# Layer norm, then per-head linear attention plus ReLU feed-forward, with residual

A Trainium2 kernel in raw Bass, and a series of changes to it. Each change is traced through the code, then its result is given.

The kernel handles 8 batches as two halves of 512 tokens each, with a written-out opening, a loop over the batches and a written-out end on every engine. The sync engine moves data, the vector and scalar engines normalise and split fp32 operands into a high and a low float32r part, GpSimd does further subtractions and additions, and in `product` the tensor engine forms each product from three matmuls. The first 256 columns of `w1` are summed on the tensor engine into `w1_sum`, and both the scalar engine (`w1_hi`) and the vector engine (`w1_lo`) read that sum. All ordering between engines is by counted semaphores such as `w1_hi_ready` and `w1_ready`.

## The inputs

The reference program's inputs, by name, type and shape:

~~~text
L0_attn_x: float32 [8, 1024, 256]
L0_attn_qkv_w: float32 [256, 768]
L0_attn_qkv_b: float32 [768]
L0_attn_proj_w: float32 [256, 256]
L0_attn_proj_b: float32 [256]
L0_ffn_W1: float32 [256, 1024]
L0_ffn_b1: float32 [1024]
L0_ffn_W2: float32 [1024, 256]
L0_ffn_b2: float32 [256]
~~~

## The kernel

This version passes the check below. Parts that the changes do not touch are left out, as marked.

~~~python
from contextlib import ExitStack
import numpy as np
import concourse.bass as bass
import concourse.mybir as mybir
F32, F32R = mybir.dt.float32, mybir.dt.float32r
ACT = mybir.ActivationFunctionType
ALU = mybir.AluOpType
AXIS = mybir.AxisListType
P = 128
BATCHES, TOKENS, C = 8, 1024, 256
HEADS = 16
D = C // HEADS
INTER = 1024
HALF = TOKENS // 2
TILES = HALF // P
PAIR = 2
PAIRS = TILES // PAIR
KC = C // P
JC = INTER // P
LN_EPS = 1e-5
NORM_EPS = 1e-12
RING = 4
PARTS = JC // 2
AHEAD = 2
BLOCK = 32
GROUPS = P // BLOCK
MOVES = GROUPS * GROUPS
def build(nc, x, qkv_w, qkv_b, proj_w, proj_b, w1, b1, w2, b2, out):
    x_halves = x.rearrange("b (u a p e) c -> (b u) p a (e c)", u=2, a=PAIRS, e=PAIR)
    out_halves = out.rearrange("b (u a p e) c -> (b u) p a (e c)", u=2, a=PAIRS, e=PAIR)
    x_blocked = x.rearrange("b (u f j) (q c) -> (b u) q j f c", u=2, j=BLOCK, q=GROUPS)
    out_blocked = out.rearrange("b (u f j) (q c) -> (b u) q j f c", u=2, j=BLOCK, q=GROUPS)
    ctx = ExitStack()
    with ctx:
        def sb(name, shape, dtype=F32):
            return ctx.enter_context(nc.sbuf_tensor(name, shape, dtype))
        def bank(name):
            return ctx.enter_context(nc.psum_tensor(name, [P, 512], F32))
        def sem(name):
            return ctx.enter_context(nc.semaphore(name))
        w1_hi, w1_lo = (sb(f"w1_{n}", [P, KC, INTER], F32R) for n in ("hi", "lo"))
        w2_hi, w2_lo = (sb(f"w2_{n}", [P, JC, KC, P], F32R) for n in ("hi", "lo"))
        wqk_hi, wqk_lo = (sb(f"wqk_{n}", [P, KC, 2 * C], F32R) for n in ("hi", "lo"))
# ... lines 44 to 109 left out
        kv_raw = kv_bank[:].rearrange("p (g w n) -> p g w n", g=KC, w=2)
        x_loaded = [sem(f"x_loaded{u}") for u in range(2)]
        x_first_loaded = sem("x_first_loaded")
        y_loaded = [sem(f"y_loaded{u}") for u in range(2)]
        w1_loaded = [sem(f"w1_loaded{part}") for part in range(PARTS)]
        w2_loaded = [sem(f"w2_loaded{n}") for n in range(3)]
        wqk_loaded, wvp_loaded = sem("wqk_loaded"), sem("wvp_loaded")
        rows_loaded, bias_o_loaded, bias_T_loaded = sem("rows_loaded"), sem("bias_o_loaded"), sem("bias_T_loaded")
        stored = [sem(f"stored{u}") for u in range(2)]
        const_set, ln_eps_set = sem("const_set"), sem("ln_eps_set")
        bias_out_ready, bias_T_ready = sem("bias_out_ready"), sem("bias_T_ready")
        second_raise_copied, w1_second_raised = sem("second_raise_copied"), sem("w1_second_raised")
        w1_raise_ready, qkv_raise_ready = sem("w1_raise_ready"), sem("qkv_raise_ready")
        qkv_rows_loaded = sem("qkv_rows_loaded")
        signs_set, warm_set, raise_rows_cleared = sem("signs_set"), sem("warm_set"), sem("raise_rows_cleared")
        w1_summed, w1_raised, w1_hi_ready, w1_ready = (sem(f"w1_{n}") for n in ("summed", "raised", "hi_ready", "lo_ready"))
        w1_first_hi_ready = sem("w1_first_hi_ready")
        wqk_raised, wqk_hi_ready, wqk_ready = (sem(f"wqk_{n}") for n in ("raised", "hi_ready", "lo_ready"))
        wv_raised = sem("wv_raised")
        w2_hi_ready, w2_ready = sem("w2_hi_ready"), sem("w2_ready")
        wvp_hi_ready, wvp_ready = sem("wvp_hi_ready"), sem("wvp_ready")
        ln_parts_done, ln_sums_done, ln_terms_done = (sem(f"ln_{n}_done") for n in ("parts", "sums", "terms"))
        ln_v_done, ln_y0_done, ln_e1_done, ln_e2_done, ln_rstd_done = (
            sem(f"ln_{n}_done") for n in ("v", "y0", "e1", "e2", "rstd"))
        ln_offset_done, xn_spread = sem("ln_offset_done"), sem("xn_spread")
        xn_done, xn_hi_done, xn_split_done = sem("xn_done"), sem("xn_hi_done"), sem("xn_split_done")
        xn_pair_spread = sem("xn_pair_spread")
        xT_pair_ready, xT_pair_hi_done, xT_pair_lo_done = (sem(f"xT_pair_{n}") for n in ("ready", "hi_done", "lo_done"))
        last_y_set = sem("last_y_set")
        x_transposed, x_moved, xT_ready = sem("x_transposed"), sem("x_moved"), sem("xT_ready")
        xT_hi_done, xT_lo_done = sem("xT_hi_done"), sem("xT_lo_done")
        qk_ready, qk_copied, qk_sq_done, qk_ss_done = (sem(f"qk_{n}") for n in ("ready", "copied", "sq_done", "ss_done"))
        qk_v_done, qk_y0_done, qk_e1_done, qk_e2_done, qk_rn_done = (
            sem(f"qk_{n}_done") for n in ("v", "y0", "e1", "e2", "rn"))
# ... lines 144 to 157 left out
        def wait(eng, semaphore, count):
            if not (isinstance(count, int) and count <= 0):
                eng.wait_ge(semaphore, count)
        def is_first(s):
            return isinstance(s, int) and s == 0
        def is_second(s):
            return isinstance(s, int) and s == 1
        def is_third(s):
            return isinstance(s, int) and s == 2
        def xn_of(s):
            return xn_first[:] if is_second(s) else y_sb[:, 0] if is_third(s) else xn[:]
        def by_tile(columns):
            return columns.rearrange("f (a p b) -> f a b p", a=PAIRS, b=PAIR)
        def in_pairs(columns):
            return columns.rearrange("f (a b p) -> f a b p", a=PAIRS, b=PAIR)
        def by_pair(tiles):
            return tiles.rearrange("p (a e) c -> p a (e c)", a=PAIRS)
        def by_block(rows):
            return rows.rearrange("p t c -> p (t c)").rearrange("p (f c) -> p f c", c=KC * BLOCK)
        def chunk_columns(j):
            return (slice(None), slice(None), slice(j * P, (j + 1) * P))
        def pair_tokens(a):
            return slice(a * PAIR * P, (a + 1) * PAIR * P)
        def part_columns(part):
            return (slice(None), slice(None), slice(part * 2 * P, (part + 1) * 2 * P))
        def by_chunk(columns):
            return columns.rearrange("p j (m k) -> p j k m", k=KC)
        def part_rows(part):
            return (slice(None), slice(part * 2, (part + 1) * 2))
        def all_batches(eng, opening, half, end, written_out=1):
            opening()
            half(0, 1, 1, False)
            end(0, False)
            with eng.Fori(1, BATCHES - written_out) as b:
                half(b, 2 * b, 0, False)
                half(b, 2 * b + 1, 1, False)
                end(b, False)
            for b in range(BATCHES - written_out, BATCHES):
                half(b, 2 * b, 0, b == BATCHES - 1)
                half(b, 2 * b + 1, 1, b == BATCHES - 1)
                end(b, b == BATCHES - 1)
        block = ctx.enter_context(nc.Block())
        @block.sync
        def _(sp):
            for n, loaded in enumerate((x_first_loaded, x_loaded[0])):
                sp.dma_start(x_sb[:, 0, 2 * n:2 * n + 2, :].rearrange("p e c -> p (e c)"), x_halves[0][:, n]).then_inc(loaded, 16)
            w1_by_chunk = w1.rearrange("(k p) n -> p k n", p=P)
            for part in range(PARTS):
                cols = part_columns(part)
                sp.dma_start(w1_raw[cols], w1_by_chunk[cols]).then_inc(w1_loaded[part], 16)
            w2_by_chunk = w2.rearrange("(j p) n -> p j n", p=P)
            sp.dma_start(w2_raw[:, 0:2], w2_by_chunk[:, 0:2]).then_inc(w2_loaded[0], 16)
            sp.dma_start(wqk_raw, qkv_w[:, 0:2 * C].rearrange("(k p) n -> p k n", p=P)).then_inc(wqk_loaded, 16)
            sp.dma_start(qkv_raise, qkv_b.partition_broadcast(P)).then_inc(qkv_rows_loaded, 16)
            sp.dma_start(qkv_first, qkv_w[0:1, :].rearrange("o n -> (o n)").partition_broadcast(P)).then_inc(qkv_rows_loaded, 16)
            sp.dma_start(w2_raw[:, 2:4], w2_by_chunk[:, 2:4]).then_inc(w2_loaded[1], 16)
            sp.dma_start(by_pair(x_sb[:, 1]), x_halves[1]).then_inc(x_loaded[1], 16)
            sp.dma_start(w2_raw[:, 4:JC], w2_by_chunk[:, 4:JC]).then_inc(w2_loaded[2], 16)
            def load_x(s, u):
                wait(sp, xn_spread if is_third(s) else xn_done, s - 1)
                sp.dma_start(by_pair(x_sb[:, u]), x_halves[s]).then_inc(x_loaded[u], 16)
            def load_y(b, u, last):
                wait(sp, stored[u], 16 * GROUPS * b)
                if last and u == 1:
                    sp.dma_start(by_pair(y_sb[:, 1]), x_halves[2 * b + 1]).then_inc(y_loaded[1], 16)
                    return
                for q in range(GROUPS):
                    rows = slice(q * BLOCK, (q + 1) * BLOCK)
                    sp.dma_start(by_block(y_sb[rows, u]), x_blocked[2 * b + u][q]).then_inc(y_loaded[u], 16)
            def store_y(b, u):
                wait(sp, y_done, TILES * (2 * b + u + 1))
                for q in range(GROUPS):
                    rows = slice(q * BLOCK, (q + 1) * BLOCK)
                    sp.dma_start(out_blocked[2 * b + u][q], by_block(y_sb[rows, u])).then_inc(stored[u], 16)
            def move(blocks, to, moved):
                by_row = blocks.rearrange("p j k a c b -> p j (k a) (c b)")
                to_pairs = to.rearrange("f k (a n) -> f (k a) n", a=PAIRS)
                run = BLOCK * PAIR
                for g in range(GROUPS):
                    for j in range(GROUPS):
                        sp.dma_start(to_pairs[j * BLOCK:(j + 1) * BLOCK, :, g * run:(g + 1) * run],
                                     by_row[g * BLOCK:(g + 1) * BLOCK, j]).then_inc(moved, 16)
            def move_q(s, u):
                wait(sp, q_transposed, s + 1)
                if u == 0:
                    wait(sp, y_done, TILES * (s - 1))
                move(q_blocks, q_raw[u], q_moved)
            def move_x(s):
                wait(sp, x_transposed, s - 1)
                move(x_blocks, xT_raw[:], x_moved)
# ... lines 248 to 254 left out
            load_x(3, 1)
            def opening():
                load_x(4, 0)
                move_x(2)
                move_q(0, 0)
            def half(b, s, u, last):
                move_q(s, u)
                if not last:
                    if not isinstance(b, int) or b < BATCHES - 2:
                        load_x(s + 4, u)
                    move_x(s + 2)
                if u == 0:
                    for stored_half in range(2):
                        store_y(b - 1, stored_half)
                if u == (0 if last else 1):
                    if isinstance(b, int) and b == 0:
                        sp.wait_ge(x_transposed, 1)
                        sp.wait_ge(xn_split_done, 3 * TILES)
                    for loaded_half in range(2):
                        load_y(b, loaded_half, last)
            def end(b, last):
                if not last:
                    return
                rows = out_halves[2 * b + 1]
                sp.wait_ge(last_o_done, 1)
                sp.dma_start(rows[:, 0], y_sb[:, 1, 0:2, :].rearrange("p e c -> p (e c)")).then_inc(stored[1], 16)
                for e in range(PAIR):
                    sp.wait_ge(last_o_done, 2 + e)
                    sp.dma_start(rows[:, 1, e * C:(e + 1) * C], y_sb[:, 1, 2 + e, :]).then_inc(stored[1], 16)
            all_batches(sp, opening, half, end, 2)
            sp.wait_ge(stored[0], 16 * GROUPS * BATCHES)
            sp.wait_ge(stored[1], 16 * (GROUPS * (BATCHES - 1) + 3))
        @block.gpsimd
        def _(pool):
            def split_xn(s, u):
                wait(pool, g_done, s - 1)
                wait(pool, xn_hi_done, s + 1)
                for t in range(TILES):
                    if t:
                        wait(pool, xn_split_done, TILES * s + t)
                    nc.gpsimd.tensor_tensor(xn_lo[:, u, t, :], xn_of(s)[:, t, :], xn_hi[:, u, t, :].bitcast(F32),
                                            ALU.subtract).then_inc(xn_split_done, 1)
            def add_last_bias(b):
                pool.wait_ge(y_loaded[1], 16 * (GROUPS * b + 1))
                nc.gpsimd.tensor_tensor(y_sb[:, 1], y_sb[:, 1],
                                        bias_out[:].unsqueeze(1).to_broadcast([P, TILES, C]),
                                        ALU.add).then_inc(last_y_set, 1)
            def add_rows(b, u):
                wait(pool, y_loaded[u], 16 * GROUPS * (b + 1))
                wait(pool, yT_spread, KC * (2 * b + u + 1))
                for t in range(TILES):
# ... lines 306 to 309 left out
            def w2_low(part):
                rows = part_rows(part)
                pool.wait_ge(w2_hi_ready, part + 1)
                nc.gpsimd.tensor_tensor(w2_lo[rows], by_chunk(w2_raw[rows]), w2_hi[rows].bitcast(F32),
                                        ALU.subtract).then_inc(w2_ready, 1)
            def less_first(cols):
                nc.gpsimd.tensor_tensor(qkv_raise[:, cols], qkv_raise[:, cols], qkv_first[:, cols],
                                        ALU.subtract).then_inc(qkv_raise_ready, 1)
# ... lines 318 to 331 left out
            for g in range(KC):
# ... lines 333 to 338 left out
                nc.gpsimd.affine_select(out=part, in_=part, compare_op=ALU.is_ge, fill=0.0, base=D - 1,
                                        pattern=[[D, heads_of_chunk], [0, D]],
                                        channel_multiplier=-1).then_inc(const_set, 1)
            def opening():
                second = part_columns(1)
                pool.wait_ge(second_raise_copied, 1)
                pool.wait_ge(w1_loaded[1], 16)
                pool.wait_ge(xn_spread, 1)
                nc.gpsimd.tensor_tensor(w1_raw[second], w1_raw[second],
                                        second_raise.unsqueeze(1).to_broadcast([P, KC, 2 * P]), ALU.add).then_inc(w1_second_raised, 1)
                pool.wait_ge(w1_ready, 4)
                w2_low(0)
                pool.wait_ge(qkv_rows_loaded, 32)
# ... lines 352 to 377 left out
                nc.gpsimd.tensor_tensor(proj_lo[:], proj_raw, proj_hi[:].bitcast(F32),
                                        ALU.subtract).then_inc(wvp_ready, 1)
            def half(b, s, u, last):
                if not last:
                    split_xn(s + 2, u)
                elif u == 0:
                    pool.wait_ge(bias_out_ready, 1)
                    add_last_bias(b)
            def end(b, last):
                if not last:
                    add_rows(b, 0)
                    add_rows(b, 1)
            all_batches(pool, opening, half, end)
        @block.scalar
        def _(act):
            def copy(to, what):
                return nc.scalar.activation(to, what, ACT.Copy)
            def ln_root(s):
                if isinstance(s, int):
                    wait(act, ln_terms_done, s + 1)
                    wait(act, ln_sums_done, s + 1)
                    nc.scalar.activation(ln_y0[:], ln_moments[:, :, 1], ACT.Abs_reciprocal_sqrt, bias=ln_eps[:]).then_inc(ln_y0_done, 1)
                    return
                wait(act, ln_v_done, s + 1)
                nc.scalar.activation(ln_y0[:], ln_v[:], ACT.Abs_reciprocal_sqrt).then_inc(ln_y0_done, 1)
            def normalise(s, u):
                wait(act, ln_offset_done, s)
                if is_third(s):
                    act.wait_ge(w1_ready, JC)
                elif isinstance(s, int) and s == 3:
                    act.wait_ge(xT_ready, KC)
# ... lines 409 to 419 left out
            def raise_first():
                act.wait_ge(xn_spread, 1)
                act.wait_ge(xT_pair_ready, KC)
                act.wait_ge(xT_ready, KC)
                nc.scalar.activation(xn[:, :, 0:1], xn[:, :, 0:1], ACT.Identity, bias=1.0).then_inc(xn_done, 1)
            def xn_high(s, u):
                wait(act, xn_done, s + 1)
                wait(act, g_done, s - 1)
                copy(xn_hi[:, u], xn_of(s)).then_inc(xn_hi_done, 1)
            def xT_high_pair(a, k):
                if a == 0:
                    act.wait_ge(xT_pair_ready, k + 1)
                else:
                    act.wait_ge(xT_ready, k + 1)
                to, transposed = xT_hi[:, 0, k, pair_tokens(a)], pair_banks[a][k][:, 0:PAIR * P]
                if k == 0:
                    done = nc.scalar.activation(to, transposed, ACT.Identity, bias=ident[:, 0:1])
                else:
                    done = copy(to, transposed)
                done.then_inc(xT_pair_hi_done if a == 0 else xT_hi_done, 1)
            def xT_high_first(s, u, k):
                wait(act, xT_ready, KC * s + k + 1)
                copy(xT_hi[:, u, k, :], first_banks[u][k][:]).then_inc(xT_hi_done, 1)
            def xT_high(s, u):
                wait(act, x_moved, 16 * MOVES * (s - 1))
                for k in range(KC):
                    copy(in_pairs(xT_hi[:, u, k, :]), by_tile(xT_raw[:, k, :])).then_inc(xT_hi_done, 1)
            def qk_out(s, u, t):
                wait(act, qk_ready, TILES * s + t + 1)
                wait(act, qk_ss_done, TILES * s + t - 1)
                nc.scalar.activation(qk_sq[:, t % 2, :], v_bank[t % 2][:], ACT.Square).then_inc(qk_sq_done, 1)
                if t == 0:
# ... lines 452 to 455 left out
                    elif is_second(s):
                        act.wait_ge(w2_ready, PARTS)
                copy(qk[u][:, t, :], v_bank[t % 2][:]).then_inc(qk_copied, 1)
            def qk_root(s):
                wait(act, qk_v_done, s + 1)
                nc.scalar.activation(qk_y0[:], qk_v[:], ACT.Abs_reciprocal_sqrt).then_inc(qk_y0_done, 1)
            def k_high(s, u):
                wait(act, k_done, s + 1)
                wait(act, g_done, s)
                copy(k_hi, qk[u][:, :, C:2 * C]).then_inc(k_hi_done, 1)
            def h_high(s, j):
                wait(act, h_ready, JC * s + j + 1)
                nc.scalar.activation(h_hi[:, j % RING, :], w_bank[j % 2][:], ACT.Relu).then_inc(h_done, 1)
            def qT_high(s, u):
                wait(act, q_moved, 16 * MOVES * (s + 1))
                for k in range(KC):
                    copy(in_pairs(qT_hi[:, u, k, :]), by_tile(q_raw[u][:, k, :])).then_inc(qT_hi_done, 1)
            def yT_out(b, u, k):
                if u == 0:
                    wait(act, y_ready, KC * b + k + 1)
                else:
                    wait(act, o_ready, 2 * KC * b + KC + k + 1)
                wait(act, yT_spread, KC * (2 * b + u - 2) + k + 1)
                nc.scalar.activation(by_tile(yT[u][:, k, :]), in_pairs(o_bank[k][:]), ACT.Identity,
                                     bias=bias_T[:, k:k + 1]).then_inc(yT_copied, 1)
            def g_high(b):
                wait(act, g_done, 2 * b + 2)
                for k in range(KC):
                    copy(g_hi[:, k, :], g_banks[k][:, 0:C]).then_inc(g_hi_done, 1)
            def m_high(b):
                wait(act, m_ready, b + 1)
                copy(m_hi[:], by_chunk(g_bank[:].rearrange("p (g n) -> p g n", g=KC))).then_inc(m_hi_done, 1)
            def w1_high(part):
                cols = part_columns(part)
                if part == 1:
                    act.wait_ge(w1_second_raised, 1)
                    raised_part = w1_raw[cols]
                else:
                    act.wait_ge(w1_raised, part - 1)
                    raised_part = w1_raw[cols]
                copy(w1_hi[cols], raised_part).then_inc(w1_hi_ready, 1)
            def w1_high_chunk(j, ready):
                act.wait_ge(w1_summed, 1)
                if j:
                    act.wait_ge(w1_ready, j)
                chunk = chunk_columns(j)
                copy(w1_hi[chunk], w1_sum[:].rearrange("p (k n) -> p k n", k=KC)[chunk]).then_inc(ready, 1)
            def w2_high(part):
                rows = part_rows(part)
                act.wait_ge(w2_loaded[min(part, 2)], 16)
                copy(w2_hi[rows], by_chunk(w2_raw[rows])).then_inc(w2_hi_ready, 1)
            for row, of_w1 in enumerate((b1.rearrange("(o n) -> o n", o=1), w1[0:1, :])):
                act.dma_start(raise_rows[raise_row + row:raise_row + row + 1, :], of_w1).then_inc(rows_loaded, 16)
            act.wait_ge(const_set, 2)
            nc.scalar.activation(unread[:], positive[:], ACT.Abs_reciprocal_sqrt)
            act.wait_ge(ln_eps_set, 1)
            act.wait_ge(const_set, 4)
            ln_root(0)
            act.wait_ge(w1_raise_ready, 1)
            copy(second_raise, w1_raise[1]).then_inc(second_raise_copied, 1)
            w1_high_chunk(0, w1_first_hi_ready)
            xT_high_pair(0, 0)
            xT_high_pair(0, 1)
            xT_high_pair(1, 0)
            xT_high_pair(1, 1)
            w1_high_chunk(1, w1_hi_ready)
            w1_high(1)
            w2_high(0)
            h_high(0, 0)
            raise_first()
            def opening():
                h_high(0, 1)
                h_high(0, 2)
                w1_high(2)
                w2_high(1)
                w1_high(3)
                h_high(0, 3)
                act.wait_ge(wqk_raised, 1)
                copy(wqk_hi[:], wqk_raw).then_inc(wqk_hi_ready, 1)
                h_high(0, 4)
                ln_root(1)
# ... lines 537 to 566 left out
                h_high(1, 2)
            def half(b, s, u, last):
                ahead = not (last and u == 1)
                if not is_second(s):
# ... lines 571 to 618 left out
                if not last and not is_second(s):
                    xT_high(s + 2, u)
            def end(b, last):
                if isinstance(b, int) and b == 0:
                    act.wait_ge(wvp_ready, 2)
                if not last:
                    yT_out(b, 1, 0)
                    yT_out(b, 1, 1)
                    if isinstance(b, int) and b == 0:
                        xT_high(3, 1)
                    return
                act.wait_ge(y_done, TILES * 2 * b + 1)
                for q in range(GROUPS):
                    rows = slice(q * BLOCK, (q + 1) * BLOCK)
                    act.dma_start(out_blocked[2 * b][q], by_block(y_sb[rows, 0])).then_inc(stored[0], 16)
            all_batches(act, opening, half, end)
        @block.vector
        def _(dve):
            def less(to, whole, high):
                return nc.vector.tensor_tensor(to, whole, high.bitcast(F32), ALU.subtract)
# ... lines 639 to 646 left out
            def variance(s, b, u):
                row_stats(s, b, u)
                moments(s)
            def row_stats(s, b, u):
# ... lines 651 to 653 left out
                else:
                    wait(dve, x_loaded[u], 16 * (b + 1))
                for t in range(TILES):
                    if first and t == TILES // 2:
                        wait(dve, x_loaded[0], 16)
                    done = nc.vector.bn_stats(ln_parts[:, t, :], x_sb[:, u, t, :])
                done.then_inc(ln_parts_done, 1)
            def moments(s):
                wait(dve, ln_parts_done, s + 1)
                if isinstance(s, int):
                    for t in range(TILES):
                        done = nc.vector.bn_aggr(ln_moments[:, t, :], ln_parts[:, t, :])
                        if t >= TILES - 2:
                            done.then_inc(ln_terms_done if t < TILES - 1 else ln_sums_done, 1)
                    wait(dve, ln_terms_done, s + 1)
                    wait(dve, ln_sums_done, s + 1)
# ... lines 670 to 684 left out
            def spread(s):
                wait(dve, xn_spread if is_second(s) else xn_done, s)
                refine(s, ln_v[:], ln_y0[:], ln_e[:], ln_rstd[:],
                      ln_y0_done, ln_e1_done, ln_e2_done, ln_rstd_done)
                nc.vector.scalar_tensor_tensor(ln_offset[:], ln_mean, -1.0, ln_rstd[:], ALU.mult,
                                               ALU.mult).then_inc(ln_offset_done, 1)
            def normalise_first():
                refine(0, ln_v[:], ln_y0[:], ln_e[:], ln_rstd[:],
                      ln_y0_done, ln_e1_done, ln_e2_done, ln_rstd_done)
                for a in range(PAIRS):
                    for t in range(a * PAIR, (a + 1) * PAIR):
                        done = nc.vector.tensor_scalar(xn[:, t, :], x_sb[:, 0, t, :], ln_mean[:, t:t + 1],
                                                       ln_rstd[:, t:t + 1], ALU.subtract, ALU.mult)
                    done.then_inc(xn_pair_spread if a == 0 else xn_spread, 1)
            def raised(weights, by):
                return nc.vector.tensor_tensor(weights, weights, by.unsqueeze(1).to_broadcast(list(weights.shape)), ALU.add)
            def raise_w1(part):
                dve.wait_ge(w1_raise_ready, part)
                dve.wait_ge(w1_loaded[part], 16)
                raised(w1_raw[part_columns(part)], w1_raise[part]).then_inc(w1_raised, 1)
            def w1_low(part):
                cols = part_columns(part)
                dve.wait_ge(w1_hi_ready, part + 1)
                less(w1_lo[cols], w1_raw[cols], w1_hi[cols]).then_inc(w1_ready, 2)
            def w1_low_chunk(j):
                cols = chunk_columns(j)
                dve.wait_ge(w1_first_hi_ready if j == 0 else w1_hi_ready, 1)
                less(w1_lo[cols], w1_sum[:].rearrange("p (k n) -> p k n", k=KC)[cols], w1_hi[cols]).then_inc(w1_ready, 1)
            def transpose_blocks(to, token_major, done):
                for a in range(PAIRS):
                    pair = token_major[:, a * PAIR:(a + 1) * PAIR, :].rearrange("p b (k j c) -> p b k j c", k=KC, c=BLOCK)
                    last = nc.vector.transpose(to[:, :, :, a].rearrange("p j k c b -> p b k j c"), pair)
                last.then_inc(done, 1)
            def transpose_x(s):
                wait(dve, xn_done, s + 1)
                wait(dve, x_moved, 16 * MOVES * (s - 2))
                transpose_blocks(x_blocks, xn_of(s), x_transposed)
            def transpose_q(s, u):
                wait(dve, q_done, s + 1)
                wait(dve, q_moved, 16 * MOVES * s)
                transpose_blocks(q_blocks, qk[u][:, :, 0:C], q_transposed)
            def xT_low_pair(a, k):
                dve.wait_ge(xT_pair_hi_done if a == 0 else xT_hi_done, k + 1)
                to, high = (t[:, 0, k, pair_tokens(a)] for t in (xT_lo, xT_hi))
                transposed = pair_banks[a][k][:, 0:PAIR * P]
                if k == 0:
                    done = nc.vector.scalar_tensor_tensor(to, transposed, ident[:, 0:1], high.bitcast(F32), ALU.add, ALU.subtract)
                else:
                    done = less(to, transposed, high)
                done.then_inc(xT_pair_lo_done if a == 0 else xT_lo_done, 1)
            def xT_low_first(s, u, k):
                wait(dve, xT_hi_done, KC * s + k + 1)
                less(xT_lo[:, u, k, :], first_banks[u][k][:], xT_hi[:, u, k, :]).then_inc(xT_lo_done, 1)
            def xT_low(s, u):
                for k in range(KC):
                    wait(dve, xT_hi_done, KC * s + k + 1)
                    less(in_pairs(xT_lo[:, u, k, :]), by_tile(xT_raw[:, k, :]), in_pairs(xT_hi[:, u, k, :])).then_inc(xT_lo_done, 1)
            def sum_squares(s, t):
                wait(dve, qk_sq_done, TILES * s + t + 1)
                nc.vector.tensor_reduce(qk_v[:, t, :], qk_sq[:, t % 2, :].rearrange("p (h d) -> p h d", d=D),
                                        AXIS.X, ALU.add).then_inc(qk_ss_done, 1)
            def bound(s):
                wait(dve, qk_ss_done, TILES * (s + 1))
                nc.vector.tensor_scalar(qk_v[:], qk_v[:], NORM_EPS * NORM_EPS, None, ALU.max).then_inc(qk_v_done, 1)
            def norms(s):
                wait(dve, qk_v_done, s + 1)
                refine(s, qk_v[:], qk_y0[:], qk_e[:], qk_rn[:],
                      qk_y0_done, qk_e1_done, qk_e2_done, qk_rn_done)
                wait(dve, qk_copied, TILES * (s + 1))
            def divide(n, u, done):
                part = qk[u][:, :, n * C:(n + 1) * C].rearrange("p t (h d) -> p t h d", d=D)
                by = qk_rn[:, :, n * HEADS:(n + 1) * HEADS].unsqueeze(3).to_broadcast([P, TILES, HEADS, D])
                nc.vector.tensor_tensor(part, part, by, ALU.mult).then_inc(done, 1)
            def k_low(s, u):
                wait(dve, k_hi_done, s + 1)
                less(k_lo, qk[u][:, :, C:2 * C], k_hi).then_inc(k_lo_done, 1)
            def qT_low(s, u):
                wait(dve, qT_hi_done, KC * (s + 1))
                to, high = (t[:, u].rearrange("f k (a b p) -> f (k a) b p", a=PAIRS, b=PAIR) for t in (qT_lo, qT_hi))
                less(to, q_raw[u].rearrange("f k (a p b) -> f (k a) b p", a=PAIRS, b=PAIR), high).then_inc(qT_lo_done, 1)
            def h_low(s, j):
                r = j % RING
                wait(dve, h_done, JC * s + j + 1)
                nc.vector.scalar_tensor_tensor(h_lo[:, r, :], w_bank[j % 2][:], 0.0, h_hi[:, r, :].bitcast(F32),
                                               ALU.max, ALU.subtract).then_inc(h_lo_done, 1)
# ... lines 770 to 788 left out
            def m_low(b):
                wait(dve, m_hi_done, b + 1)
                less(m_lo[:], by_chunk(g_bank[:].rearrange("p (g n) -> p g n", g=KC)), m_hi[:]).then_inc(m_lo_done, 1)
            def add_attention(b, k, last):
                wait(dve, o_ready, (2 * b * KC) + k + 1)
                wait(dve, yT_copied, KC * 2 * b + k + 1)
                to = by_tile(yT[0][:, k, :])
                nc.vector.tensor_tensor(to, in_pairs((last_banks if last else v_bank)[k][:]), to, ALU.add).then_inc(yT_added, 1)
            def spread_y(b, u, k):
                if u == 0:
# ... lines 799 to 803 left out
                rows = y_rows[:, u].rearrange("p t c -> p (t c)").rearrange("p (f c k) -> p k f c", c=BLOCK, k=KC)
                nc.vector.transpose(rows[:, k], yT[u][:, k, :].rearrange("p (f j) -> p f j", j=BLOCK)).then_inc(yT_spread, 1)
            def add_rows(b):
                dve.wait_ge(y_loaded[0], 16 * GROUPS * (b + 1))
                dve.wait_ge(yT_spread, KC * (2 * b + 1))
                nc.vector.tensor_tensor(y_sb[:, 0], y_sb[:, 0], y_rows[:, 0], ALU.add).then_inc(y_done, 1)
            def add_last(b):
                dve.wait_ge(last_y_set, 1)
                for n, (begin, stop, bank_of) in enumerate(((0, 2, o_bank[0]), (2, 3, o_bank[1]), (3, 4, v_bank[0]))):
                    dve.wait_ge(o_ready, 2 * KC * b + KC + n + 1)
                    tiles = y_sb[:, 1, begin:stop, :].rearrange("p t (m k) -> p t m k", k=KC)
                    by_channel = bank_of[:, 0:(stop - begin) * C].rearrange("p (t k m) -> p t m k", k=KC, m=P)
                    nc.vector.tensor_tensor(tiles, by_channel, tiles, ALU.add).then_inc(last_o_done, 1)
            nc.vector.memset(warm, 0.0).then_inc(warm_set, 1)
            nc.vector.memset(raise_rows[0:raise_row], 0.0).then_inc(raise_rows_cleared, 1)
            variance(0, 0, 0)
            normalise_first()
            dve.wait_ge(const_set, 4)
            w1_low_chunk(0)
            xT_low_pair(0, 0)
            xT_low_pair(0, 1)
            xT_low_pair(1, 0)
            xT_low_pair(1, 1)
            w1_low_chunk(1)
            w1_low(1)
            h_low(0, 0)
            def opening():
                h_low(0, 1)
                raise_w1(2)
                raise_w1(3)
                h_low(0, 2)
                w1_low(2)
                dve.wait_ge(qkv_raise_ready, 1)
                dve.wait_ge(wqk_loaded, 16)
# ... lines 838 to 877 left out
                divide(1, 1, k_done)
            def half(b, s, u, last):
                ahead = not (last and u == 1)
                if not is_second(s):
# ... lines 882 to 938 left out
                else:
                    qT_low(s, u)
            def end(b, last):
                if last:
                    for k in range(KC):
                        add_attention(b, k, last)
                        spread_y(b, 0, k)
                else:
                    for k in range(KC):
                        add_attention(b, k, last)
                    for k in range(KC):
                        spread_y(b, 0, k)
                if last:
                    add_rows(b)
                    add_last(b)
                    return
                for k in range(KC):
                    spread_y(b, 1, k)
            all_batches(dve, opening, half, end)
        @block.tensor
        def _(pe):
            def product(to, left, right, first=True, last=True, shared=False):
                nc.tensor.matmul(to, left[0], right[0], start=first, stop=False, skip_group_check=shared)
                nc.tensor.matmul(to, left[0], right[1], start=False, stop=False, skip_group_check=shared)
                return nc.tensor.matmul(to, left[1], right[0], start=False, stop=last, skip_group_check=shared)
            def tile(t):
                return slice(t * P, (t + 1) * P)
            def raise_by(to, first):
                return nc.tensor.matmul(to, raise_signs[0:raise_row + 2], raise_rows[:, first:first + to.shape[1]], start=True, stop=True)
            def raise_first_part():
# ... lines 969 to 974 left out
                for k in range(KC):
                    done = nc.tensor.matmul(sums[k], ident[:], w1_raw[:, k, 0:2 * P],
                                            start=False, stop=k == KC - 1, skip_group_check=True)
                done.then_inc(w1_summed, 1)
            def transpose_pair(a):
                pe.wait_ge(xn_pair_spread if a == 0 else xn_spread, 1)
                for k in range(KC):
                    for e in range(PAIR):
                        done = nc.tensor.transpose(pair_banks[a][k][:, tile(e)], xn[:, a * PAIR + e, k * P:(k + 1) * P],
                                                   ident[:])
                    done.then_inc(xT_pair_ready if a == 0 else xT_ready, 1)
            def transpose_x(s, u):
                wait(pe, xn_done, s + 1)
                for k in range(KC):
                    for t in range(TILES):
                        done = nc.tensor.transpose(first_banks[u][k][:, tile(t)], xn_of(s)[:, t, k * P:(k + 1) * P],
                                                   ident[:])
                    done.then_inc(xT_ready, 1)
# ... lines 993 to 1006 left out
            def ffn_up(s, u, j):
                if is_first(s):
                    wait(pe, w1_ready, j + 1)
                wait(pe, h_lo_done, JC * s + j - 1)
                for k in range(KC):
                    done = product(w_bank[j % 2][:],
                                   (w1_hi[:, k, tile(j)], w1_lo[:, k, tile(j)]),
                                   (xT_hi[:, u, k, :], xT_lo[:, u, k, :]), k == 0, k == KC - 1)
                done.then_inc(h_ready, 1)
            def ffn_up_first():
                def part(k, a, weights, of, first=False, last=False):
                    return nc.tensor.matmul(w_bank[0][:, pair_tokens(a)], weights[:, k, tile(0)], of[:, 0, k, pair_tokens(a)],
                                            start=first, stop=last, skip_group_check=True)
                pe.wait_ge(w1_first_hi_ready, 1)
                for k in range(KC):
                    pe.wait_ge(xT_pair_hi_done, k + 1)
                    part(k, 0, w1_hi, xT_hi, first=k == 0)
                pe.wait_ge(w1_ready, 1)
                for k in range(KC):
                    part(k, 0, w1_lo, xT_hi)
                for k in range(KC):
                    pe.wait_ge(xT_pair_lo_done, k + 1)
                    part(k, 0, w1_hi, xT_lo)
                for k in range(KC):
                    pe.wait_ge(xT_hi_done, k + 1)
                    part(k, 1, w1_hi, xT_hi)
                for k in range(KC):
                    part(k, 1, w1_lo, xT_hi)
                for k in range(KC):
                    pe.wait_ge(xT_lo_done, k + 1)
                    done = part(k, 1, w1_hi, xT_lo, last=k == KC - 1)
                done.then_inc(h_ready, 1)
            def chunks(columns):
                return columns.rearrange("p k m -> p (k m)")
            def ffn_down(s, batch, u, j, last=False):
                if is_first(s):
                    wait(pe, w2_ready, j // 2 + 1)
                wait(pe, h_lo_done, JC * s + j + 1)
                r = j % RING
                if last and u == 1:
# ... lines 1047 to 1093 left out
            def project(b):
                wait(pe, kv_done, b + 1)
                for g in range(KC):
                    done = product(g_bank[:, g * C:(g + 1) * C], (kv_hi[:, g, :], kv_lo[:, g, :]),
                                   (proj_hi[:, g, :], proj_lo[:, g, :]))
                done.then_inc(m_ready, 1)
# ... lines 1100 to 1117 left out
            def keep_warm(count):
                for _ in range(count):
                    nc.tensor.matmul(w_bank[0][:, 0:P], warm, warm, start=True, stop=True)
# ... lines 1121 to 1132 left out
            raise_by(w1_raise[3], 6 * P).then_inc(w1_raise_ready, 1)
            def opening():
                for j in range(JC):
                    if j + AHEAD < JC:
# ... lines 1137 to 1152 left out
                    if j == 7:
                        query_key(1, 1, 3)
                        gather(0, 0, 0)
            def half(b, s, u, last):
                ahead = not (last and u == 1)
                for j in range(JC):
# ... lines 1159 to 1180 left out
                    if j == (6 if ahead else 4) and u == 1:
                        project(b)
            def end(b, last):
                if last:
                    attend_last(b)
                    return
                wait(pe, qk_copied, TILES * (2 * b + 3))
                attend(b, 0, v_bank)
                attend(b, 1, o_bank)
            all_batches(pe, opening, half, end)
INPUTS = {"L0_attn_x": "x", "L0_attn_qkv_w": "qkv_w", "L0_attn_qkv_b": "qkv_b", "L0_attn_proj_w": "proj_w",
          "L0_attn_proj_b": "proj_b", "L0_ffn_W1": "w1", "L0_ffn_b1": "b1", "L0_ffn_W2": "w2", "L0_ffn_b2": "b2"}
def kernel(**inputs):
# ... lines 1194 to 1197 left out
    for name, short in INPUTS.items():
        arrays[short] = np.ascontiguousarray(inputs[name])
        tensors[short] = nc.dram_tensor(short, arrays[short].shape, mybir.dt.from_np(arrays[short].dtype),
                                        kind="ExternalInput").ap()
    tensors["out"] = nc.dram_tensor("out", arrays["x"].shape, F32, kind="ExternalOutput").ap()
# ... lines 1203 to 1205 left out
~~~

## The check

Each version is built for the chip and then run in the instruction-level simulator with its race detector on. The run must end, and the outputs must be finite and agree with the reference within bounds. A version can fail by a data race (a PSUM bank conflict among them), a semaphore race, a deadlock, NaN or inf, wrong values, a read of memory that it has not written, or a refusal by the build. The simulator fills memory that was never written with NaN and refuses most reads of bytes that still belong to an earlier tile.

## Change 1, to the kernel above

~~~diff
--- before.py
+++ after.py
@@ -123,7 +123,6 @@
         qkv_rows_loaded = sem("qkv_rows_loaded")
         signs_set, warm_set, raise_rows_cleared = sem("signs_set"), sem("warm_set"), sem("raise_rows_cleared")
         w1_summed, w1_raised, w1_hi_ready, w1_ready = (sem(f"w1_{n}") for n in ("summed", "raised", "hi_ready", "lo_ready"))
-        w1_first_hi_ready = sem("w1_first_hi_ready")
         wqk_raised, wqk_hi_ready, wqk_ready = (sem(f"wqk_{n}") for n in ("raised", "hi_ready", "lo_ready"))
         wv_raised = sem("wv_raised")
         w2_hi_ready, w2_ready = sem("w2_hi_ready"), sem("w2_ready")
@@ -487,7 +486,10 @@
                 copy(m_hi[:], by_chunk(g_bank[:].rearrange("p (g n) -> p g n", g=KC))).then_inc(m_hi_done, 1)
             def w1_high(part):
                 cols = part_columns(part)
-                if part == 1:
+                if part == 0:
+                    act.wait_ge(w1_summed, 1)
+                    raised_part = w1_sum[:].rearrange("p (k n) -> p k n", k=KC)
+                elif part == 1:
                     act.wait_ge(w1_second_raised, 1)
                     raised_part = w1_raw[cols]
                 else:
@@ -513,12 +515,11 @@
             ln_root(0)
             act.wait_ge(w1_raise_ready, 1)
             copy(second_raise, w1_raise[1]).then_inc(second_raise_copied, 1)
-            w1_high_chunk(0, w1_first_hi_ready)
+            w1_high(0)
             xT_high_pair(0, 0)
             xT_high_pair(0, 1)
             xT_high_pair(1, 0)
             xT_high_pair(1, 1)
-            w1_high_chunk(1, w1_hi_ready)
             w1_high(1)
             w2_high(0)
             h_high(0, 0)
@@ -708,7 +709,7 @@
                 less(w1_lo[cols], w1_raw[cols], w1_hi[cols]).then_inc(w1_ready, 2)
             def w1_low_chunk(j):
                 cols = chunk_columns(j)
-                dve.wait_ge(w1_first_hi_ready if j == 0 else w1_hi_ready, 1)
+                dve.wait_ge(w1_hi_ready, 1)
                 less(w1_lo[cols], w1_sum[:].rearrange("p (k n) -> p k n", k=KC)[cols], w1_hi[cols]).then_inc(w1_ready, 1)
             def transpose_blocks(to, token_major, done):
                 for a in range(PAIRS):
@@ -819,9 +820,9 @@
             variance(0, 0, 0)
             normalise_first()
             dve.wait_ge(const_set, 4)
-            w1_low_chunk(0)
             xT_low_pair(0, 0)
             xT_low_pair(0, 1)
+            w1_low_chunk(0)
             xT_low_pair(1, 0)
             xT_low_pair(1, 1)
             w1_low_chunk(1)
@@ -1017,21 +1018,20 @@
                 def part(k, a, weights, of, first=False, last=False):
                     return nc.tensor.matmul(w_bank[0][:, pair_tokens(a)], weights[:, k, tile(0)], of[:, 0, k, pair_tokens(a)],
                                             start=first, stop=last, skip_group_check=True)
-                pe.wait_ge(w1_first_hi_ready, 1)
+                pe.wait_ge(w1_hi_ready, 1)
                 for k in range(KC):
                     pe.wait_ge(xT_pair_hi_done, k + 1)
                     part(k, 0, w1_hi, xT_hi, first=k == 0)
-                pe.wait_ge(w1_ready, 1)
-                for k in range(KC):
-                    part(k, 0, w1_lo, xT_hi)
                 for k in range(KC):
                     pe.wait_ge(xT_pair_lo_done, k + 1)
                     part(k, 0, w1_hi, xT_lo)
                 for k in range(KC):
                     pe.wait_ge(xT_hi_done, k + 1)
                     part(k, 1, w1_hi, xT_hi)
-                for k in range(KC):
-                    part(k, 1, w1_lo, xT_hi)
+                pe.wait_ge(w1_ready, 1)
+                for a in range(PAIRS):
+                    for k in range(KC):
+                        part(k, a, w1_lo, xT_hi)
                 for k in range(KC):
                     pe.wait_ge(xT_lo_done, k + 1)
                     done = part(k, 1, w1_hi, xT_lo, last=k == KC - 1)
~~~

The first part of `w1_hi` is now written by one `w1_high(0)` copy signalled on `w1_hi_ready`, and the vector and tensor engines take the `w1_lo` work of chunk 0 later. Two things are to be checked: whether every `w1_hi_ready` count waited for implies that the columns then read are written, and whether each half of `w_bank[0]` accumulates all its products under the single `start`.

`w1_high(0)` waits for `w1_summed` and copies 256 columns per `k` into `part_columns(0)`, which is chunks 0 and 1 of `w1_hi`. Its increment takes `w1_hi_ready` to 1, and `w1_high(1)` to `w1_high(3)` take it to 2, 3 and 4. Both `w1_low_chunk` calls and `ffn_up_first` ask for 1, and `w1_low(part)` asks for `part + 1`, so each count covers the columns read. The scalar read of `w1_sum` has also ended before either vector read begins.

In `ffn_up_first` only the matmul with `k` and `a` both 0 sets `start`. The Trainium skill's page "PSUM — Partial Sum Buffer" states that this clears the written bits of the whole 2 KiB bank, so columns 256 to 511 are overwritten by their first product and added to afterwards. Each half receives two products of each kind, six in all.

The moved wait for `w1_ready` at 1 is met by `w1_low_chunk(0)`. That follows `xT_low_pair(0, 1)`, which waits for scalar copies issued before any wait on `h_ready`, so no circle forms.

Verdict: it passes the check.

Result: the version passed the check.

## Change 2, to the kernel above

~~~diff
--- before.py
+++ after.py
@@ -27,7 +27,8 @@
 MOVES = GROUPS * GROUPS
 def build(nc, x, qkv_w, qkv_b, proj_w, proj_b, w1, b1, w2, b2, out):
     x_halves = x.rearrange("b (u a p e) c -> (b u) p a (e c)", u=2, a=PAIRS, e=PAIR)
-    out_halves = out.rearrange("b (u a p e) c -> (b u) p a (e c)", u=2, a=PAIRS, e=PAIR)
+    x_tiles = x.rearrange("b (u t p) c -> (b u) p t c", u=2, t=TILES)
+    out_tiles = out.rearrange("b (u t p) c -> (b u) p t c", u=2, t=TILES)
     x_blocked = x.rearrange("b (u f j) (q c) -> (b u) q j f c", u=2, j=BLOCK, q=GROUPS)
     out_blocked = out.rearrange("b (u f j) (q c) -> (b u) q j f c", u=2, j=BLOCK, q=GROUPS)
     ctx = ExitStack()
@@ -215,11 +216,14 @@
             sp.dma_start(w2_raw[:, 4:JC], w2_by_chunk[:, 4:JC]).then_inc(w2_loaded[2], 16)
             def load_x(s, u):
                 wait(sp, xn_spread if is_third(s) else xn_done, s - 1)
-                sp.dma_start(by_pair(x_sb[:, u]), x_halves[s]).then_inc(x_loaded[u], 16)
+                if isinstance(s, int) and s == 2 * BATCHES - 1:
+                    sp.dma_start(x_sb[:, u], x_tiles[s]).then_inc(x_loaded[u], 16)
+                else:
+                    sp.dma_start(by_pair(x_sb[:, u]), x_halves[s]).then_inc(x_loaded[u], 16)
             def load_y(b, u, last):
                 wait(sp, stored[u], 16 * GROUPS * b)
                 if last and u == 1:
-                    sp.dma_start(by_pair(y_sb[:, 1]), x_halves[2 * b + 1]).then_inc(y_loaded[1], 16)
+                    sp.dma_start(y_sb[:, 1], x_tiles[2 * b + 1]).then_inc(y_loaded[1], 16)
                     return
                 for q in range(GROUPS):
                     rows = slice(q * BLOCK, (q + 1) * BLOCK)
@@ -275,13 +279,13 @@
             def end(b, last):
                 if not last:
                     return
-                rows = out_halves[2 * b + 1]
+                rows = out_tiles[2 * b + 1]
                 sp.wait_ge(last_o_done, 1)
-                sp.dma_start(rows[:, 0], y_sb[:, 1, 0:2, :].rearrange("p e c -> p (e c)")).then_inc(stored[1], 16)
-                for e in range(PAIR):
-                    sp.wait_ge(last_o_done, 2 + e)
-                    sp.dma_start(rows[:, 1, e * C:(e + 1) * C], y_sb[:, 1, 2 + e, :]).then_inc(stored[1], 16)
-            all_batches(sp, opening, half, end, 2)
+                sp.dma_start(rows[:, 0:2], y_sb[:, 1, 0:2, :]).then_inc(stored[1], 16)
+                for t in range(2, TILES):
+                    sp.wait_ge(last_o_done, t)
+                    sp.dma_start(rows[:, t], y_sb[:, 1, t, :]).then_inc(stored[1], 16)
+            all_batches(sp, opening, half, end, 3)
             sp.wait_ge(stored[0], 16 * GROUPS * BATCHES)
             sp.wait_ge(stored[1], 16 * (GROUPS * (BATCHES - 1) + 3))
         @block.gpsimd
@@ -496,8 +500,6 @@
                 copy(w1_hi[cols], raised_part).then_inc(w1_hi_ready, 1)
             def w1_high_chunk(j, ready):
                 act.wait_ge(w1_summed, 1)
-                if j:
-                    act.wait_ge(w1_ready, j)
                 chunk = chunk_columns(j)
                 copy(w1_hi[chunk], w1_sum[:].rearrange("p (k n) -> p k n", k=KC)[chunk]).then_inc(ready, 1)
             def w2_high(part):
~~~

The final half is loaded and stored through `x_tiles` and `out_tiles`, sync writes out three batches, and `w1_high_chunk` no longer waits on `w1_ready`. Two things are to be checked: whether `x_sb`, `y_sb[:, 1]` and `out` hold the final half in one token order, and whether the accesses to `w1_sum` by `w1_high_chunk(1, w1_hi_ready)` and `w1_low_chunk(0)` are safe without that wait.

`x_tiles` and `out_tiles` put token `128t + p` of a half at partition `p` of tile `t`. With three batches written out, `half` sees `b` = 5 as a Python integer, so `load_x(s + 4, u)` receives 15 and takes the `x_tiles` branch. `load_y` fills `y_sb[:, 1]` from `x_tiles[2 * b + 1]`, and the stores go to `out_tiles` after `last_o_done` at 1, 2 and 3. The final half has one order throughout.

`w1_sum` is filled by matmuls and holds 2 × 256 fp32 columns, one 2048-byte PSUM bank with both chunks in it. `w1_low_chunk(0)` reads it on the vector engine once `w1_first_hi_ready` is 1. The scalar engine meanwhile passes four `xT_high_pair` calls, whose waits lead back through the transposes to no vector instruction after `normalise_first`, and `w1_high_chunk(1, w1_hi_ready)` then waits for `w1_summed` alone.

Nothing orders these two reads. The Trainium skill's page "PSUM — Partial Sum Buffer" states that two engines in one bank and quadrant collide, reads at disjoint columns included, so this is a data race.

Verdict: it fails with a data race.

Result: the version failed with a data race.

~~~text
PsumBankConflict: PSUM bank conflict (core 0): Activation READ(v_bank0) and the earlier DVE READ(v_bank0) both use PSUM bank 2, partitions 0-31, and nothing orders them: the earlier instruction is DVE instruction #19 and engine Activation is only synchronized with DVE instructions through #18. Two engines may not access one 2048-byte PSUM bank within the same 32-partition quadrant at the same time, reads included and whether or not their bytes overlap (here partitions 0-127 on DVE and 0-127 on Activation): the bank is one single-ported RAM per partition and the hardware does not arbitrate. On trn2 the NEFF runs to completion and NRT reports TRAINIUM_NC_ERROR_TYPE_PSUM_COLLISION (NRT_EXEC_COMPLETED_WITH_ERR, code 1004), a colliding read can return corrupted data and a colliding Activation or DVE write is mostly dropped; measured for every pairing of a PE write, an Activation read or write and a DVE read or write in one block, clean across quadrants and across banks. Order the two with a semaphore wait, or put them on different banks. (neuron-cc's scheduler fences such pairs, in a pass concourse does not run; Tile serializes the accesses to each PSUM bank.)
[cut]
~~~

## Change 3, on top of change 1

~~~diff
--- before.py
+++ after.py
@@ -123,6 +123,7 @@
         qkv_rows_loaded = sem("qkv_rows_loaded")
         signs_set, warm_set, raise_rows_cleared = sem("signs_set"), sem("warm_set"), sem("raise_rows_cleared")
         w1_summed, w1_raised, w1_hi_ready, w1_ready = (sem(f"w1_{n}") for n in ("summed", "raised", "hi_ready", "lo_ready"))
+        w1_first_hi_ready = sem("w1_first_hi_ready")
         wqk_raised, wqk_hi_ready, wqk_ready = (sem(f"wqk_{n}") for n in ("raised", "hi_ready", "lo_ready"))
         wv_raised = sem("wv_raised")
         w2_hi_ready, w2_ready = sem("w2_hi_ready"), sem("w2_ready")
@@ -520,6 +521,7 @@
             xT_high_pair(0, 1)
             xT_high_pair(1, 0)
             xT_high_pair(1, 1)
+            w1_high_chunk(1, w1_hi_ready)
             w1_high(1)
             w2_high(0)
             h_high(0, 0)
@@ -1022,16 +1024,17 @@
                 for k in range(KC):
                     pe.wait_ge(xT_pair_hi_done, k + 1)
                     part(k, 0, w1_hi, xT_hi, first=k == 0)
+                pe.wait_ge(w1_ready, 1)
+                for k in range(KC):
+                    part(k, 0, w1_lo, xT_hi)
                 for k in range(KC):
                     pe.wait_ge(xT_pair_lo_done, k + 1)
                     part(k, 0, w1_hi, xT_lo)
                 for k in range(KC):
                     pe.wait_ge(xT_hi_done, k + 1)
                     part(k, 1, w1_hi, xT_hi)
-                pe.wait_ge(w1_ready, 1)
-                for a in range(PAIRS):
-                    for k in range(KC):
-                        part(k, a, w1_lo, xT_hi)
+                for k in range(KC):
+                    part(k, 1, w1_lo, xT_hi)
                 for k in range(KC):
                     pe.wait_ge(xT_lo_done, k + 1)
                     done = part(k, 1, w1_hi, xT_lo, last=k == KC - 1)
~~~

The `w1_first_hi_ready` semaphore and the `w1_high_chunk(1, w1_hi_ready)` call return beside `w1_high(0)`, and `ffn_up_first` takes its `w1_lo` products earlier again. Two things are to be checked: whether `w1_hi_ready` reaches each count that `w1_low` waits for only after that part of `w1_hi` is written, and whether the chunk 1 write to `w1_hi` is ordered against its readers.

`w1_high(0)` already writes both chunks and takes `w1_hi_ready` to 1. The returned call takes it to 2 and `w1_high(1)` to 3. `w1_low(1)` waits for `part + 1`, which is 2, so it may read columns 256 to 511 of `w1_hi` while `w1_high(1)` is still to write them. That is a fault, but `w1_low(1)` cannot begin until the returned copy has completed, so the conflict below is met first.

The returned copy waits for `w1_ready` at 1, which orders it after `w1_low_chunk(0)` but not after `w1_low_chunk(1)`. `w1_low_chunk(1)` waits for `w1_hi_ready` at 1, given long before by `w1_high(0)`. It follows `xT_low_pair(1, 1)`, which is released by `xT_high_pair(1, 1)`, the scalar instruction just ahead of the copy. Both are then free at once, in either order.

The copy rewrites columns 128 to 255 of `w1_hi` that the subtract reads, and before that both read `w1_sum`, one PSUM bank of 512 fp32 columns. The Trainium skill's page "PSUM — Partial Sum Buffer" counts two such reads as a collision, so the bank is raced.

Verdict: it fails with a data race.

Result: the version failed with a data race.

~~~text
PsumBankConflict: PSUM bank conflict (core 0): Activation READ(v_bank0) and the earlier DVE READ(v_bank0) both use PSUM bank 2, partitions 0-31, and nothing orders them: the earlier instruction is DVE instruction #24 and engine Activation is only synchronized with DVE instructions through #21. Two engines may not access one 2048-byte PSUM bank within the same 32-partition quadrant at the same time, reads included and whether or not their bytes overlap (here partitions 0-127 on DVE and 0-127 on Activation): the bank is one single-ported RAM per partition and the hardware does not arbitrate. On trn2 the NEFF runs to completion and NRT reports TRAINIUM_NC_ERROR_TYPE_PSUM_COLLISION (NRT_EXEC_COMPLETED_WITH_ERR, code 1004), a colliding read can return corrupted data and a colliding Activation or DVE write is mostly dropped; measured for every pairing of a PE write, an Activation read or write and a DVE read or write in one block, clean across quadrants and across banks. Order the two with a semaphore wait, or put them on different banks. (neuron-cc's scheduler fences such pairs, in a pass concourse does not run; Tile serializes the accesses to each PSUM bank.)
[cut]
~~~

## Change 4, to the kernel above

~~~diff
--- before.py
+++ after.py
@@ -487,7 +487,10 @@
                 copy(m_hi[:], by_chunk(g_bank[:].rearrange("p (g n) -> p g n", g=KC))).then_inc(m_hi_done, 1)
             def w1_high(part):
                 cols = part_columns(part)
-                if part == 1:
+                if part == 0:
+                    act.wait_ge(w1_summed, 1)
+                    raised_part = w1_sum[:].rearrange("p (k n) -> p k n", k=KC)
+                elif part == 1:
                     act.wait_ge(w1_second_raised, 1)
                     raised_part = w1_raw[cols]
                 else:
@@ -513,7 +516,7 @@
             ln_root(0)
             act.wait_ge(w1_raise_ready, 1)
             copy(second_raise, w1_raise[1]).then_inc(second_raise_copied, 1)
-            w1_high_chunk(0, w1_first_hi_ready)
+            w1_high(0)
             xT_high_pair(0, 0)
             xT_high_pair(0, 1)
             xT_high_pair(1, 0)
~~~

The scalar engine's first weight copy becomes `w1_high(0)`, which reads both chunks from `w1_sum` and signals `w1_hi_ready`, in place of `w1_high_chunk(0, w1_first_hi_ready)`. Two things are to be checked: whether the `w1_hi_ready` counts still match the parts that `w1_low` reads, and whether `w1_first_hi_ready` reaches the count that `w1_low_chunk(0)` and `ffn_up_first` wait for.

`w1_high(0)` takes `w1_hi_ready` to 1, `w1_high_chunk(1, w1_hi_ready)` would take it to 2 and `w1_high(1)` to 3. `w1_low(1)` waits for 2, so its count would be met before `w1_high(1)` had written part 1. The counts are one ahead of the parts, but the vector engine has to pass `w1_low_chunk(0)` before it reaches `w1_low(1)`.

`w1_first_hi_ready` was raised by the scalar call that received it as `ready`, and the diff replaces that call with one that raises `w1_hi_ready`. It stays at 0. `w1_low_chunk(0)` waits for it at 1, so the vector engine stops there and `w1_ready` stays at 0. `ffn_up_first` opens with `pe.wait_ge(w1_first_hi_ready, 1)`, so the tensor engine stops too.

The scalar engine finishes its four `xT_high_pair` copies and stops in `w1_high_chunk(1, w1_hi_ready)`, which needs `w1_ready` at 1 from the stopped vector engine. GpSimd, in its `opening`, needs `w1_ready` at 4. No engine can supply the missing count, and the program deadlocks.

Verdict: it deadlocks.

Result: the version deadlocked.

~~~text
DeadlockException: Deadlock detected!
simulate(): machine quiescent with 15 timeline(s) still parked — deadlock:
  The program has branches, so an instruction said to be still to come may never run.
  Core 0: PE is stuck at I-2001 (EventSemaphore, just before kernel.py:1021): w1_first_hi_ready (Sem135) is 0 and must be >= 1. Nothing found on this core adds to it.
  Core 0: DVE is stu
~~~

## Change 5, to the kernel above

~~~diff
--- before.py
+++ after.py
@@ -27,7 +27,8 @@
 MOVES = GROUPS * GROUPS
 def build(nc, x, qkv_w, qkv_b, proj_w, proj_b, w1, b1, w2, b2, out):
     x_halves = x.rearrange("b (u a p e) c -> (b u) p a (e c)", u=2, a=PAIRS, e=PAIR)
-    out_halves = out.rearrange("b (u a p e) c -> (b u) p a (e c)", u=2, a=PAIRS, e=PAIR)
+    x_tiles = x.rearrange("b (u t p) c -> (b u) p t c", u=2, t=TILES)
+    out_tiles = out.rearrange("b (u t p) c -> (b u) p t c", u=2, t=TILES)
     x_blocked = x.rearrange("b (u f j) (q c) -> (b u) q j f c", u=2, j=BLOCK, q=GROUPS)
     out_blocked = out.rearrange("b (u f j) (q c) -> (b u) q j f c", u=2, j=BLOCK, q=GROUPS)
     ctx = ExitStack()
@@ -215,11 +216,14 @@
             sp.dma_start(w2_raw[:, 4:JC], w2_by_chunk[:, 4:JC]).then_inc(w2_loaded[2], 16)
             def load_x(s, u):
                 wait(sp, xn_spread if is_third(s) else xn_done, s - 1)
-                sp.dma_start(by_pair(x_sb[:, u]), x_halves[s]).then_inc(x_loaded[u], 16)
+                if isinstance(s, int) and s == 2 * BATCHES - 1:
+                    sp.dma_start(x_sb[:, u], x_tiles[s]).then_inc(x_loaded[u], 16)
+                else:
+                    sp.dma_start(by_pair(x_sb[:, u]), x_halves[s]).then_inc(x_loaded[u], 16)
             def load_y(b, u, last):
                 wait(sp, stored[u], 16 * GROUPS * b)
                 if last and u == 1:
-                    sp.dma_start(by_pair(y_sb[:, 1]), x_halves[2 * b + 1]).then_inc(y_loaded[1], 16)
+                    sp.dma_start(y_sb[:, 1], x_tiles[2 * b + 1]).then_inc(y_loaded[1], 16)
                     return
                 for q in range(GROUPS):
                     rows = slice(q * BLOCK, (q + 1) * BLOCK)
@@ -275,13 +279,13 @@
             def end(b, last):
                 if not last:
                     return
-                rows = out_halves[2 * b + 1]
+                rows = out_tiles[2 * b + 1]
                 sp.wait_ge(last_o_done, 1)
-                sp.dma_start(rows[:, 0], y_sb[:, 1, 0:2, :].rearrange("p e c -> p (e c)")).then_inc(stored[1], 16)
-                for e in range(PAIR):
-                    sp.wait_ge(last_o_done, 2 + e)
-                    sp.dma_start(rows[:, 1, e * C:(e + 1) * C], y_sb[:, 1, 2 + e, :]).then_inc(stored[1], 16)
-            all_batches(sp, opening, half, end, 2)
+                sp.dma_start(rows[:, 0:2], y_sb[:, 1, 0:2, :]).then_inc(stored[1], 16)
+                for t in range(2, TILES):
+                    sp.wait_ge(last_o_done, t)
+                    sp.dma_start(rows[:, t], y_sb[:, 1, t, :]).then_inc(stored[1], 16)
+            all_batches(sp, opening, half, end, 3)
             sp.wait_ge(stored[0], 16 * GROUPS * BATCHES)
             sp.wait_ge(stored[1], 16 * (GROUPS * (BATCHES - 1) + 3))
         @block.gpsimd
@@ -819,9 +823,9 @@
             variance(0, 0, 0)
             normalise_first()
             dve.wait_ge(const_set, 4)
-            w1_low_chunk(0)
             xT_low_pair(0, 0)
             xT_low_pair(0, 1)
+            w1_low_chunk(0)
             xT_low_pair(1, 0)
             xT_low_pair(1, 1)
             w1_low_chunk(1)
@@ -1017,7 +1021,7 @@
                 def part(k, a, weights, of, first=False, last=False):
                     return nc.tensor.matmul(w_bank[0][:, pair_tokens(a)], weights[:, k, tile(0)], of[:, 0, k, pair_tokens(a)],
                                             start=first, stop=last, skip_group_check=True)
-                pe.wait_ge(w1_first_hi_ready, 1)
+                pe.wait_ge(w1_hi_ready, 1)
                 for k in range(KC):
                     pe.wait_ge(xT_pair_hi_done, k + 1)
                     part(k, 0, w1_hi, xT_hi, first=k == 0)
~~~

The final half moves through `x_tiles` and `out_tiles`, sync writes out three batches, `w1_low_chunk(0)` runs later, and `ffn_up_first` opens on `w1_hi_ready`. Two things are to be checked: whether the waits among `w1_high_chunk(1, w1_hi_ready)`, `w1_low_chunk(0)` and `ffn_up_first` form no cycle, and whether `x_sb`, `y_sb[:, 1]` and `out` agree on the final half's token order.

`w1_high_chunk(0, w1_first_hi_ready)` needs only `w1_summed`. The four `xT_high_pair` calls need transposes that `ffn_up_first` already relied on through `xT_pair_hi_done` and `xT_hi_done`. After the first pair, `xT_low_pair(0, 1)` and then `w1_low_chunk(0)` run and raise `w1_ready` to 1. That frees `w1_high_chunk(1, w1_hi_ready)`, which raises `w1_hi_ready` to 1 and opens `ffn_up_first`. The first scalar wait on `h_ready` comes later, in `h_high(0, 0)`, so the chain has no cycle. It also proves chunk 0 of `w1_hi` complete, because `w1_low_chunk(0)` waited for `w1_first_hi_ready`, and it keeps the accesses to `w1_sum` one after another.

With three batches written out, `b` = 5 is a Python integer and `load_x` receives `s` = 15, so `x_sb` is filled from `x_tiles`, token `128t + p` at tile `t`, partition `p`. `y_sb[:, 1]` comes from `x_tiles[2 * b + 1]` in the same order, `add_last` adds tiles 0 and 1, then tile 2, then tile 3, and `out_tiles` stores that order in three transfers, matching the 3 in the final count waited for on `stored[1]`.

Verdict: it passes the check.

Result: the version passed the check.

## Change 6, on top of change 5

~~~diff
--- before.py
+++ after.py
@@ -500,8 +500,6 @@
                 copy(w1_hi[cols], raised_part).then_inc(w1_hi_ready, 1)
             def w1_high_chunk(j, ready):
                 act.wait_ge(w1_summed, 1)
-                if j:
-                    act.wait_ge(w1_ready, j)
                 chunk = chunk_columns(j)
                 copy(w1_hi[chunk], w1_sum[:].rearrange("p (k n) -> p k n", k=KC)[chunk]).then_inc(ready, 1)
             def w2_high(part):
~~~

The wait on `w1_ready` that `w1_high_chunk` made for a nonzero `j` is removed. Two things are to be checked: whether the accesses to `w1_sum` by `w1_high_chunk(1, w1_hi_ready)` and `w1_low_chunk(0)` are safe without that wait, and whether `w1_hi_ready` at 1 still guarantees `ffn_up_first` that chunk 0 of `w1_hi` is written.

`w1_sum` is written by matmuls and holds 512 fp32 columns, one 2 KiB PSUM bank with chunk 0 and chunk 1 interleaved. `w1_low_chunk(0)` reads it on the vector engine after `xT_low_pair(0, 1)`, which needs `xT_pair_hi_done` at 2. From that count on, the scalar engine goes through `xT_high_pair(1, 0)` and `xT_high_pair(1, 1)` to `w1_high_chunk(1, w1_hi_ready)`. Those pairs wait for `xT_ready`, which rests on `xn_spread` from `normalise_first`, ahead of `w1_low_chunk(0)`. The chunk copy itself now waits for `w1_summed` alone.

The deleted `act.wait_ge(w1_ready, j)` was what placed that copy after the subtract. The two reads can now fall in the same bank and the same quadrants at the same time. PSUM does not arbitrate between two engines even when both only read, so this is a data race.

For the second place, the semaphore chain from chunk 0 through `w1_first_hi_ready` and `w1_ready` to `w1_hi_ready` is gone. Only the order of six activations on the scalar queue links chunk 0 to that count. The race on `w1_sum` does not depend on this.

Verdict: it fails with a data race.

Result: the version failed with a data race.

~~~text
PsumBankConflict: PSUM bank conflict (core 0): Activation READ(v_bank0) and the earlier DVE READ(v_bank0) both use PSUM bank 2, partitions 0-31, and nothing orders them: the earlier instruction is DVE instruction #21 and engine Activation is only synchronized with DVE instructions through #18. Two engines may not access one 2048-byte PSUM bank within the same 32-partition quadrant at the same time, reads included and whether or not their bytes overlap (here partitions 0-127 on DVE and 0-127 on Activation): the bank is one single-ported RAM per partition and the hardware does not arbitrate. On trn2 the NEFF runs to completion and NRT reports TRAINIUM_NC_ERROR_TYPE_PSUM_COLLISION (NRT_EXEC_COMPLETED_WITH_ERR, code 1004), a colliding read can return corrupted data and a colliding Activation or DVE write is mostly dropped; measured for every pairing of a PE write, an Activation read or write and a DVE read or write in one block, clean across quadrants and across banks. Order the two with a semaphore wait, or put them on different banks. (neuron-cc's scheduler fences such pairs, in a pass concourse does not run; Tile serializes the accesses to each PSUM bank.)
[cut]
~~~
